# A change to a kernel

A Trainium2 kernel in Tile for eight cores. Each change is traced through the code before it is run; then its result is given, and at the end why.

## The inputs

From the reference program:

~~~python
kernel_name = 'mk_prb_d1_jaxref_r8_7908f4'
~~~

The reference program's inputs, by name, type and shape, before any split over the cores:

~~~text
L0_attn_x: bfloat16 [16, 512, 128]
L0_attn_Wqkv: bfloat16 [384, 128]
L0_attn_Wout: bfloat16 [128, 128]
L0_ffn_Wq: bfloat16 [128, 128]
L0_ffn_Wk_c: bfloat16 [128, 32]
L0_ffn_Wv_c: bfloat16 [128, 32]
L0_ffn_Wk: bfloat16 [32, 128]
L0_ffn_Wv: bfloat16 [32, 128]
L0_ffn_Wo: bfloat16 [128, 128]
L0_ffn_W_shared_in: bfloat16 [128, 512]
L0_ffn_W_shared_out: bfloat16 [256, 128]
L0_ffn_W1_shared: bfloat16 [128, 512]
L0_ffn_W2_experts: bfloat16 [8, 256, 128]
L0_ffn_Wg_gate: bfloat16 [128, 2]
L0_ffn_We_gate: bfloat16 [128, 8]
L0_ffn_group_bias: bfloat16 [2]
L0_ffn_expert_bias: bfloat16 [8]
L0_ffn_norm1_w: bfloat16 [128]
L0_ffn_norm2_w: bfloat16 [128]
~~~

## The kernel

This version passes the check below.

~~~python
import numpy as np
from concourse import mybir
from concourse.libnrt import PhysicalAddress, get_dma_mask_from_physical, logical_to_physical_core_id
from concourse.masks import make_identity
ACT = mybir.ActivationFunctionType
ALU = mybir.AluOpType
AX = mybir.AxisListType
BF = mybir.dt.bfloat16
F32 = mybir.dt.float32
EPS = 1e-6
SCALE = float(1.0 / np.sqrt(8.0))
SAFE = 70.0
EXP_FLOOR = float(np.exp(-50.0))
AV_LAG = 300
def input_shard_spec():
    return {"L0_attn_x": (("core_a", "core_b", "hbm"), None, None)}
def _tables():
    inv = 1.0 / 10000.0 ** (np.arange(0, 8, 2, dtype=np.float32) / 8)
    ang = np.arange(512, dtype=np.float32)[:, None] * inv[None, :]
    d = (np.arange(128) % 8) // 2
    a = ang[:, d].T.reshape(128, 128, 4).transpose(0, 2, 1).reshape(128, 512)
    rope = np.stack([np.cos(a), np.sin(a)], 1).astype(np.float32)
    cf = np.zeros((128, 64), np.float32)
    ones = np.zeros((128, 4, 32), np.float32)
    blk = np.zeros((128, 16), np.float32)
    for i in range(8):
        cf[(np.arange(128) % 64) // 8 == i, i] = 1
    cf[8::16, 21] = EPS
    for i in range(4):
        ones[:, i, 8 * i:8 * i + 8] = 1
        for j in range(4):
            cf[:, 32 + 4 * i + j] = j < i
            cf[:, 48 + 4 * i + j] = j > i
    blk[np.arange(128), np.arange(128) // 8] = 1
    sel = np.zeros((128, 2, 128), np.float32)
    for j in range(4):
        for th in range(2):
            for tt in range(2):
                for d in range(8):
                    sel[8 * (4 * j + 2 * th + tt) + d, th, 32 * j + 16 * tt + d] = 1
    return rope, cf, np.concatenate([ones.reshape(128, 128), blk, sel.reshape(128, 256)], 1)
def kernel(tc, ins, outs):
    nc = tc.nc
    V, S, T, G = nc.vector, nc.scalar, nc.tensor, nc.gpsimd
    x_d = ins["L0_attn_x"]
    import ml_dtypes
    rope_np, cf_np, cb_np = _tables()
    rope_d = nc.inline_tensor(rope_np.reshape(128, 1024), name="rope_c")
    f32_d = nc.inline_tensor(cf_np, name="f32_c")
    pad = np.zeros((128, 2, 2048), ml_dtypes.bfloat16)
    for h in range(2):
        pad[32 * h + 8::64, h] = 1
    pad_d = nc.inline_tensor(pad.reshape(128, 4096), name="pad_c")
    bf_d = nc.inline_tensor(cb_np.astype(ml_dtypes.bfloat16), name="bf_c")
    with tc.sbuf_pool(name="cst", bufs=1) as cst, tc.sbuf_pool(name="wk", bufs=2) as wk, \
            tc.sbuf_pool(name="kp", bufs=1) as kp, \
            tc.sbuf_pool(name="ep", bufs=10) as ep, \
            tc.psum_pool(name="ps_e", bufs=2) as ps_e, tc.psum_pool(name="ps_a", bufs=1) as ps_a, \
            tc.psum_pool(name="ps_w", bufs=2) as ps_w, tc.psum_pool(name="ps_f", bufs=1) as ps_f:
        def ftile(dt=F32):
            t = ps_f.tile([128, 2048 // (2 if dt == BF else 4)], dt, name="fps", tag="f")
            return t
        def wtile(dt=F32, n=512, name="w"):
            t = ps_w.tile([128, 2048 // (2 if dt == BF else 4)], dt, name="wps", tag="w")
            return t
        x_sb = cst.tile([128, 2, 4, 128], BF, name="x_sb")
        nc.sync.dma_start(out=x_sb[:, 0], in_=x_d[0].rearrange("(p a) d -> p a d", a=4))
        nc.sync.dma_start(out=x_sb[:, 1], in_=x_d[1].rearrange("(p a) d -> p a d", a=4))
        wkvc = cst.tile([128, 64], BF, name="wkvc")
        nc.scalar.dma_start(out=wkvc[:, 0:32], in_=ins["L0_ffn_Wk_c"][:, :])
        nc.sync.dma_start(out=wkvc[:, 32:64], in_=ins["L0_ffn_Wv_c"][:, :])
        wkv = cst.tile([64, 2, 128], BF, name="wkv")
        G.memset(wkv[:], 0.0)
        ident = cst.tile([128, 128], BF, name="ident")
        make_identity(nc, ident[:])
        mhalf = cst.tile([128, 4], F32, name="mhalf")
        G.memset(mhalf[:], -0.5)
        identf = cst.tile([128, 128], F32, name="identf")
        make_identity(nc, identf[:])
        one_r = cst.tile([1, 128], BF, name="one_r")
        G.memset(one_r[:], 1.0)
        nc.scalar.dma_start(out=wkv[0:32, 0, :], in_=ins["L0_ffn_Wk"][:, :])
        nc.sync.dma_start(out=wkv[32:64, 1, :], in_=ins["L0_ffn_Wv"][:, :])
        gate = []
        def fetch(out, src, eng=nc.sync):
            d = eng.dma_start(out=out, in_=src)
            if gate:
                tc.add_manual_dep(d.ins, gate[0].ins.name,
                                  mybir.DependencyInfo(mybir.DependencyClass.NoSync, mybir.DependencyReason.DATA), reason="later")
        def load(name, shape, src, eng=nc.sync):
            t = cst.tile(shape, BF, name=name)
            fetch(t[:], src, eng)
            return t
        w2 = cst.tile([128, 7, 128], BF, name="w2")
        nc.scalar.dma_start(out=w2[:, 0, :], in_=ins["L0_ffn_Wq"][:, :])
        wqkv = load("wqkv", [128, 3, 128], ins["L0_attn_Wqkv"].rearrange("(a p) d -> p a d", p=128))
        wout = load("wout", [128, 128], ins["L0_attn_Wout"][:, :])
        rope = cst.tile([128, 2, 512], F32, name="rope")
        nc.sync.dma_start(out=rope[:].rearrange("p a t -> p (a t)"), in_=rope_d[:, :])
        cf = cst.tile([128, 64], F32, name="cf")
        nc.sync.dma_start(out=cf[:], in_=f32_d[:, :])
        cb = load("cb", [128, 400], bf_d[:, :])
        ones_i = cb[:, 0:128].rearrange("p (i k) -> p i k", i=4)
        blk = cb[:, 128:144]
        sel = cb[:, 144:400].rearrange("p (h k) -> p h k", h=2)
        vpad = []
        for k in range(4):
            vp = cst.tile([128, 4, 4, 2, 96], BF, name=f"vpad{k}")
            vpad.append(vp)
        q4s = [cst.tile([128, 4, 512], BF, name=f"q4{b}") for b in range(2)]
        k4s = [None, None]
        def zero(t, pat):
            G.memset(t[:].rearrange(pat).bitcast(mybir.dt.uint32), 0)
        def clear(vp):
            zero(vp, "p a b c d -> p (a b c d)")
            G.memset(vp[:].rearrange("p a j h (t c) -> p (a j h) t c", c=48)[:, :, :, 8:9], 1.0)
        xnf = cst.tile([128, 2, 4, 128], F32, name="xnf")
        xn = cst.tile([128, 2, 2, 4, 128], BF, name="xn")
        xnT = cst.tile([128, 2, 2, 512], BF, name="xnT")
        def rsqrt_small(out, in_, add):
            t = wk.tile([128, 4], F32, name="rs_t")
            V.tensor_scalar(t[:], in_, scalar1=add, scalar2=None, op0=ALU.add)
            G.tensor_tensor(out, t[:], mhalf[:], op=ALU.pow)
        norms = {}
        def statistics(b):
            st = wk.tile([128, 4, 6], F32, name="st")
            ag = wk.tile([128, 4, 2], F32, name="ag")
            for a in range(4):
                V.bn_stats(st[:, a, :], x_sb[:, b, a, :])
            for a in range(4):
                V.bn_aggr(ag[:, a, :], st[:, a, :])
            rs = wk.tile([128, 4], F32, name="rs")
            rsqrt_small(rs[:], ag[:, :, 1], 1e-5)
            norms[b] = ag, rs
        def layer_norm(b):
            ag, rs = norms[b]
            for a in range(4):
                (G if b else V).tensor_scalar(xnf[:, b, a, :], x_sb[:, b, a, :], scalar1=ag[:, a, 0:1], scalar2=rs[:, a:a + 1],
                                              op0=ALU.subtract, op1=ALU.mult)
            (G if b else V).tensor_copy(xn[:, b, 0], xnf[:, b])
            (G if b else V).tensor_tensor(xn[:, b, 1], xnf[:, b], xn[:, b, 0], op=ALU.subtract)
            for h in range(2):
                tp = wtile(BF)
                for a in range(4):
                    norms["mm", b, h] = T.transpose(tp[:, 128 * a:128 * a + 128], xn[:, b, h, a, :], ident[:])
                (V.tensor_copy if h == 0 or b else S.copy)(xnT[:, b, h, :], tp[:, 0:512])
        def weights2():
            wkvcT = cst.tile([64, 128], BF, name="wkvcT")
            tp = wtile(BF)
            T.transpose(tp[0:64, 0:128], wkvc[:], ident[:])
            V.tensor_copy(wkvcT[:], tp[0:64, 0:128])
            pw = wtile()
            T.matmul(pw[:, 0:256], lhsT=wkvcT[:], rhs=wkv[:].rearrange("p a b -> p (a b)"), start=True, stop=True)
            S.copy(w2[:, 2, :], pw[:, 0:128])
            S.copy(w2[:, 6, :], pw[:, 128:256])
            V.tensor_tensor(w2[:, 4, :], pw[:, 0:128], w2[:, 2, :], op=ALU.subtract)
            for s in (0, 2, 4):
                src = w2[:, s, :].rearrange("p (h t) -> p h t", t=2)
                dst = w2[:, s + 1, :].rearrange("p (h t) -> p h t", t=2)
                S.mul(dst[:, :, 0:1], src[:, :, 1:2], -1.0)
                S.copy(dst[:, :, 1:2], src[:, :, 0:1])
        wT = cst.tile([128, 4, 128], BF, name="wT")
        def weights1():
            tp = ftile(BF)
            for a in range(4):
                mm = T.transpose(tp[:, 128 * a:128 * a + 128], wqkv[:, a, :] if a < 3 else wout[:], ident[:])
                tc.add_manual_dep(mm.ins, norms["mm", 0, 0].ins.name,
                                  mybir.DependencyInfo(mybir.DependencyClass.NoSync, mybir.DependencyReason.DATA), reason="order")
            S.copy(wT[:].rearrange("p a b -> p (a b)"), tp[:, 0:512])
        wpad = cst.tile([128, 2, 2, 128], BF, name="wpad")
        def weights_out():
            p = wtile()
            for n, w in ((0, wo[:]), (1, wT[:, 3, :])):
                for th in range(2):
                    T.matmul(p[:, 256 * n + 128 * th:256 * n + 128 * th + 128], lhsT=sel[:, th, :], rhs=w, start=True, stop=True)
            V.tensor_copy(wpad[:].rearrange("p n h d -> p (n h d)"), p[:])
        nb = cst.tile([128, 2, 128], F32, name="nb")
        def weights_ffn():
            pn = ftile()
            T.matmul(pn[:, 0:256], lhsT=one_r[:], rhs=n12[:].rearrange("p a b -> p (a b)"), start=True, stop=True)
            V.tensor_copy(nb[:].rearrange("p a b -> p (a b)"), pn[:, 0:256])
        def queries_keys(at, b, copy=V.tensor_copy, tile=wtile):
            hi, lo = xnT[:, b, 0, :], xnT[:, b, 1, :]
            qT = cst.tile([128, 512], BF, name=f"qT{at}{b}")
            kT = cst.tile([128, 512], BF, name=f"kT{at}{b}")
            for which, dst in ((0, qT), (1, kT)):
                if at == 0:
                    p = tile()
                    T.matmul(p[:], lhsT=wT[:, which, :], rhs=hi, start=True, stop=True)
                    copy(dst[:], p[:])
                else:
                    tt = []
                    for r in range(2):
                        p = wtile()
                        mm = [(2 * which + r, hi), (2 * which + r, lo)] + ([(4 + r, hi)] if which else [])
                        for n, (wi, xx) in enumerate(mm):
                            T.matmul(p[:], lhsT=w2[:, wi, :], rhs=xx, start=(n == 0), stop=(n == len(mm) - 1))
                        t = wk.tile([128, 512], F32, name=f"rope{r}", tag=("th", "u")[r])
                        V.tensor_tensor(t[:], p[:], rope[:, r, :], op=ALU.mult)
                        tt.append(t)
                    (G if b else V).tensor_tensor(dst[:], tt[0][:], tt[1][:], op=ALU.add)
            return qT, kT
        def head_values(at, b):
            vp = vpad[2 * at + b]
            p = wtile()
            for kc in range(4):
                T.matmul(p[:, 128 * kc:128 * kc + 128], lhsT=xnT[:, b, 0, 128 * kc:128 * kc + 128],
                         rhs=(wT[:, 2, :] if at == 0 else w2[:, 6, :]), start=True, stop=True)
            copy = S.copy if b == 0 else V.tensor_copy
            dst = vp[:].rearrange("p a j h (t c) -> p (a j h) t c", c=48)
            copy(dst[:, :, :, 0:8], p[:].rearrange("p (a t d) -> p a t d", t=2, d=8))
            return vp
        def masked(b, kT):
            km = kp.tile([128, 8, 512], BF, name=f"km{b}", tag=f"kk{2 * b}")
            for i in (0, 4, 1, 5, 2, 6, 3, 7):
                (G if b else V).tensor_scalar(km[:, i, :], kT[:], scalar1=cf[:, i:i + 1], scalar2=None, op0=ALU.mult)
            return km
        def spread(b, qT, kT, name, slot):
            for src, n in ((qT, "q"), (kT, "k")):
                bounce = tc.dram_tile([128, 512], BF, name=f"{n}d{name}{b}")
                nc.sync.dma_start(out=bounce[:, :], in_=src[:])
                for g in range(4):
                    dst = q4s[slot] if n == "q" else k4s[slot][g % 2]
                    d = nc.sync.dma_start(out=dst[32 * g:32 * g + 8, :, :],
                                          in_=bounce[32 * g:32 * g + 32, :].rearrange("(t d) f -> d t f", t=4))
            return d
        def rowmax(b, name, ts, slot, more=False, last=False):
            q4, k4 = q4s[slot], k4s[slot]
            for t in ts:
                mp = wk.tile([128, 16], BF, name="mp")
                for qc in range(4):
                    for n, g in enumerate((0, 2, 1, 3)):
                        p = ftile() if more and (4 * qc + n) % 3 == 2 else wtile()
                        r = slice(64 * (g // 2), 64 * (g // 2) + 64)
                        T.matmul(p[:], lhsT=q4[r, t, 128 * qc:128 * qc + 128], rhs=k4[g % 2][r, t, :], start=True, stop=True)
                        V.tensor_reduce(mp[:, 4 * g + qc:4 * g + qc + 1], p[:], op=ALU.max, axis=AX.X, negate=True)
                tp = wtile(BF)
                if last:
                    for qc in range(4):
                        T.transpose(tp[0:4, 128 * qc:128 * qc + 128], mp[:, qc:16:4], ident[:])
                    mT = wk.tile([4, 512], BF, name="mT4")
                    with tc.high_priority():
                        S.copy(mT[:], tp[0:4, 0:512])
                    nc.sync.dma_start(out=q4[8:128:32, t, :], in_=mT[:])
                    continue
                T.transpose(tp[0:16, 0:128], mp[:], ident[:])
                mT = wk.tile([16, 128], BF, name="mT")
                V.tensor_copy(mT[:], tp[0:16, 0:128])
                bounce = tc.dram_tile([16, 128], BF, name=f"md{name}{b}{t}")
                nc.sync.dma_start(out=bounce[:, :], in_=mT[:])
                nc.sync.dma_start(out=q4[8:128:32, t, :], in_=bounce[:, :].rearrange("(g c) f -> g (c f)", g=4))
        def attend(at, b, vp, plain=None, clip=False, slot=0, before=None, final=False, tile=None):
            num = {}
            def scores(t, kc):
                es = []
                for h in range(2):
                    p = ps_e.tile([128, 2, 512], F32, name="pe")
                    for gg in range(2):
                        cs = slice(128 * kc, 128 * kc + 128)
                        r = slice(64 * gg, 64 * gg + 64)
                        if plain is not None:
                            l, rr = plain[1][r, 4 * h + t, cs], plain[0][r, :]
                        else:
                            l, rr = k4s[slot][h][r, t, cs], q4s[slot][r, t, :]
                        T.matmul(p[:, gg, :], lhsT=l, rhs=rr, start=True, stop=True)
                    e = ep.tile([128, 2, 512], BF, name="e")
                    last = S.activation(e[:].rearrange("p a b -> p (a b)"), p[:].rearrange("p a b -> p (a b)"), ACT.Exp, scale=SCALE)
                    if clip:
                        on_pool = h == 0 and kc % 2 == 0 and not (final and t == 3)
                        last = (G if on_pool else V).tensor_scalar(e[:], e[:], scalar1=EXP_FLOOR, scalar2=None, op0=ALU.max)
                    es.append(e)
                return t, kc, es, last
            def values(t, kc, es, last):
                th, tt = t // 2, t % 2
                if th not in num:
                    n = tile() if tile else ps_a.tile([128, 512], F32, name="num")
                    num[th] = n
                todo = [(num[th], lambda j: vp[:, kc, j, th, 32 * tt:32 * tt + 32], tt == 0 and kc == 0, tt == 1 and kc == 3)]
                for dst, lhs, start, stop in todo:
                    first = None
                    for j in range(4):
                        with tc.high_priority(offset=None if first else -AV_LAG):
                            mm = T.matmul(dst[32 * j:32 * j + 32, :], lhsT=lhs(j), rhs=es[j % 2][:, j // 2, :], start=start, stop=stop)
                        kind = mybir.DependencyClass.NoSync if first else mybir.DependencyClass.Sync
                        tc.add_manual_dep(mm.ins, (first or last).ins.name, mybir.DependencyInfo(kind, mybir.DependencyReason.DATA),
                                          reason="the four heads' products side by side")
                        first = first or mm
            def normalize(th):
                fast = b != at and th == 1
                nS = wk.tile([128, 512], F32, name="nS")
                with tc.high_priority():
                    if at == 0:
                        S.activation(nS[:], num[th][:], ACT.Identity, bias=cf[:, 21:22])
                    else:
                        S.copy(nS[:], num[th][:])
                if fast:
                    def later():
                        rp = wtile()
                        for a in range(4):
                            T.transpose(rp[:, 128 * a:128 * a + 128], nS[:, 128 * a:128 * a + 128], identf[:])
                        rv = rp[:].rearrange("p (a h d) -> p a h d", a=4, h=8)
                        rc = wk.tile([128, 4, 8], F32, name="rc")
                        V.reciprocal(rc[:], rv[:, :, :, 8])
                        oN = wk.tile([128, 4, 8, 16], BF, name="oN")
                        V.tensor_tensor(oN[:], rv, rc[:].unsqueeze(3).to_broadcast([128, 4, 8, 16]), op=ALU.mult)
                        tp = ftile(BF)
                        for a in range(4):
                            T.transpose(tp[:, 128 * a:128 * a + 128], oN[:, a].rearrange("p h d -> p (h d)"), ident[:])
                        oT = cst.tile([128, 512], BF, name=f"oT{at}{b}{th}")
                        V.tensor_copy(oT[:], tp[:, 0:512])
                        return oT, wpad[:, 1 - at, th, :]
                    return later
                d1 = tc.dram_tile([8, 512], F32, name=f"d1{at}{b}{th}")
                d2 = tc.dram_tile([8, 512], F32, name=f"d2{at}{b}{th}")
                dC = wk.tile([128, 32], F32, name="dC")
                rS = wk.tile([128, 512], F32, name="rS", tag="rS")
                nc.sync.dma_start(out=d1[:, :], in_=nS[8:128:16, :])
                nc.sync.dma_start(out=dC[:], in_=d1[:].rearrange("h (s c) -> (h s) c", s=16))
                V.reciprocal(dC[:], dC[:])
                nc.sync.dma_start(out=d2[:].rearrange("h (s c) -> (h s) c", s=16), in_=dC[:])
                nc.sync.dma_start(out=rS[:], in_=d2[:].unsqueeze(1).to_broadcast([8, 16, 512]))
                oT = cst.tile([128, 512], BF, name=f"oT{at}{b}{th}")
                G.tensor_tensor(oT[:], nS[:], rS[:], op=ALU.mult)
                return oT, wpad[:, 1 - at, th, :]
            out = []
            def flush(held):
                values(*held)
                if held[0] % 2 == 1 and held[1] == 3:
                    out.append(normalize(held[0] // 2))
            held = []
            for t in range(4):
                while final and t == 3 and held:
                    flush(held.pop(0))
                yield
                if before:
                    before(t)
                for kc in range(4):
                    held.append(scores(t, kc))
                    if len(held) > (2 if clip else 1):
                        flush(held.pop(0))
            while held:
                flush(held.pop(0))
            return out
        def ready(parts):
            return [x() if callable(x) else x for x in parts]
        def run(gen):
            while True:
                try:
                    next(gen)
                except StopIteration as e:
                    return e.value
        def project(p, parts):
            for a in range(4):
                for n, (oT, w) in enumerate(parts):
                    T.matmul(p[:, 128 * a:128 * a + 128], lhsT=oT[:, 128 * a:128 * a + 128], rhs=w, start=(n == 0), stop=(n == len(parts) - 1))
        def rms_stat(y):
            ms = wk.tile([128, 4], F32, name="ms")
            junk = wk.tile([128, 128], F32, name="junk")
            for a in range(4):
                V.scalar_tensor_tensor(junk[:], y[:, a, :], 1.0 / 128.0, y[:, a, :], op0=ALU.mult, op1=ALU.mult, accum_out=ms[:, a:a + 1])
            rs = wk.tile([128, 4], F32, name="rs2")
            rsqrt_small(rs[:], ms[:], EPS)
            return rs
        def ffn(b, oT, res, early=True):
            p = ftile()
            project(p, oT)
            y = wk.tile([128, 4, 128], F32, name="y", tag="y")
            V.tensor_tensor(y[:], p[:].rearrange("p (a d) -> p a d", a=4), xnf[:, b], op=ALU.add)
            rs = rms_stat(y)
            x2f = wk.tile([128, 4, 128], F32, name="x2f")
            x2 = wk.tile([128, 4, 128], BF, name="x2")
            x2l = wk.tile([128, 4, 128], BF, name="x2l")
            for a in range(4):
                V.scalar_tensor_tensor(x2f[:, a, :], y[:, a, :], rs[:, a:a + 1], nb[:, 0, :], op0=ALU.mult, op1=ALU.mult)
            V.tensor_copy(x2[:], x2f[:])
            G.tensor_tensor(x2l[:], x2f[:], x2[:], op=ALU.subtract)
            x2T = wk.tile([128, 2, 512], BF, name="x2T")
            tp = ftile(BF)
            for n, xx in enumerate((x2, x2l)):
                for a in range(4):
                    T.transpose(tp[:, 512 * n + 128 * a:512 * n + 128 * a + 128], xx[:, a, :], ident[:])
                with tc.high_priority():
                    S.copy(x2T[:, n], tp[:, 512 * n:512 * n + 512])
            x2T, x2lT = x2T[:, 0], x2T[:, 1]
            pg = ftile()
            for a in range(4):
                o = pg[:, 16 * a:16 * a + 10]
                T.matmul(o, lhsT=x2T[:, 128 * a:128 * a + 128], rhs=wg[:], start=True, stop=False)
                T.matmul(o, lhsT=x2lT[:, 128 * a:128 * a + 128], rhs=wg[:], start=False, stop=False)
                T.matmul(o, lhsT=one_r[:], rhs=gb[:], start=False, stop=True)
            L = wk.tile([128, 4, 16], F32, name="L")
            V.tensor_copy(L[:, :, 0:10], pg[:, 0:64].rearrange("p (a e) -> p a e", a=4)[:, :, 0:10])
            def sm(n, name):
                return wk.tile([128, 4, n], F32, name=name)
            d, s0, nd, eg, Eg, mx, ex, den = sm(1, "gd"), sm(1, "gs0"), sm(1, "gnd"), sm(1, "geg"), sm(4, "gE"), sm(1, "gmx"), sm(4, "gex"), sm(1, "gden")
            V.tensor_tensor(d[:], L[:, :, 8:9], L[:, :, 9:10], op=ALU.subtract)
            V.tensor_scalar(s0[:], d[:], scalar1=0.0, scalar2=None, op0=ALU.is_ge)
            V.scalar_tensor_tensor(nd[:], d[:], -1.0, d[:], op0=ALU.mult, op1=ALU.min)
            with tc.high_priority():
                S.activation(eg[:], nd[:], ACT.Exp)
            V.tensor_tensor(Eg[:], L[:, :, 0:4], L[:, :, 4:8], op=ALU.subtract)
            V.tensor_tensor(Eg[:], Eg[:], s0[:].to_broadcast([128, 4, 4]), op=ALU.mult)
            V.tensor_tensor(Eg[:], Eg[:], L[:, :, 4:8], op=ALU.add)
            V.tensor_reduce(mx[:], Eg[:], op=ALU.max, axis=AX.X)
            V.tensor_tensor(Eg[:], Eg[:], mx[:].to_broadcast([128, 4, 4]), op=ALU.subtract)
            with tc.high_priority():
                S.activation(ex[:], Eg[:], ACT.Exp)
            V.tensor_reduce(den[:], ex[:], op=ALU.add, axis=AX.X)
            V.scalar_tensor_tensor(den[:], eg[:], 1.0, den[:], op0=ALU.add, op1=ALU.mult)
            V.reciprocal(den[:], den[:])
            ge, gt = wk.tile([128, 4, 4, 4], F32, name="gge"), wk.tile([128, 4, 4, 4], F32, name="ggt")
            ej = ex[:].unsqueeze(2).to_broadcast([128, 4, 4, 4])
            ei = ex[:].unsqueeze(3).to_broadcast([128, 4, 4, 4])
            lo = cf[:, 32:48].rearrange("p (i j) -> p i j", i=4).unsqueeze(1).to_broadcast([128, 4, 4, 4])
            up = cf[:, 48:64].rearrange("p (i j) -> p i j", i=4).unsqueeze(1).to_broadcast([128, 4, 4, 4])
            V.tensor_tensor(ge[:], ej, ei, op=ALU.is_ge)
            V.tensor_tensor(gt[:], ej, ei, op=ALU.is_gt)
            V.tensor_tensor(ge[:], ge[:], lo, op=ALU.mult)
            V.tensor_tensor(gt[:], gt[:], up, op=ALU.mult)
            V.tensor_tensor(ge[:], ge[:], gt[:], op=ALU.add)
            rk = sm(4, "grk")
            V.tensor_reduce(rk[:], ge[:], op=ALU.add, axis=AX.X)
            V.scalar_tensor_tensor(ex[:], rk[:], 1.5, ex[:], op0=ALU.is_lt, op1=ALU.mult)
            V.tensor_tensor(ex[:], ex[:], den[:].to_broadcast([128, 4, 4]), op=ALU.mult)
            w8 = sm(8, "gw8")
            V.tensor_tensor(w8[:, :, 0:4], ex[:], s0[:].to_broadcast([128, 4, 4]), op=ALU.mult)
            V.tensor_tensor(w8[:, :, 4:8], ex[:], w8[:, :, 0:4], op=ALU.subtract)
            yield
            hT = wk.tile([128, 2, 2, 512], BF, name="hT")
            for s, w in ((0, wsi), (1, w1s)):
                for c in range(2):
                    pb = ftile()
                    T.matmul(pb[:], lhsT=w[:, 256 + 128 * c:384 + 128 * c], rhs=x2T, start=True, stop=True)
                    u = wk.tile([128, 512], F32, name="u", tag="u")
                    with tc.high_priority():
                        S.mul(u[:], pb[:], 0.5)
                    pa = ftile()
                    T.matmul(pa[:], lhsT=w[:, 128 * c:128 * c + 128], rhs=x2T, start=True, stop=True)
                    th = wk.tile([128, 512], F32, name="th", tag="th")
                    with tc.high_priority():
                        S.activation(th[:], pa[:], ACT.Tanh, scale=0.5)
                    V.scalar_tensor_tensor(th[:], th[:], 1.0, pa[:], op0=ALU.add, op1=ALU.mult)
                    G.tensor_tensor(hT[:, s, c, :], th[:], u[:], op=ALU.mult)
            yield
            f = wk.tile([128, 4, 128], F32, name="f", tag="y")
            ms = wk.tile([128, 4], F32, name="ms")
            for a in range(4):
                cs = slice(128 * a, 128 * a + 128)
                z = wk.tile([128, 8, 128], BF, name="z")
                for hf in range(2):
                    py = ftile()
                    for c in range(2):
                        T.matmul(py[:], lhsT=hT[:, 1, c, cs], rhs=w2e[:, c, 4 * hf:4 * hf + 4, :].rearrange("p e d -> p (e d)"),
                                 start=(c == 0), stop=(c == 1))
                    if hf:
                        for e in range(4):
                            with tc.high_priority():
                                S.activation(z[:, 4 + e, :], py[:, 128 * e:128 * e + 128], ACT.Copy, scale=w8[:, a, 4 + e:5 + e])
                        continue
                    V.tensor_tensor(z[:, 0:4, :], py[:].rearrange("p (e d) -> p e d", e=4),
                                    w8[:, a, 0:4].unsqueeze(2).to_broadcast([128, 4, 128]), op=ALU.mult)
                pf = ftile()
                o = pf[:, 0:128]
                T.matmul(o, lhsT=ident[:], rhs=x2[:, a, :], start=True, stop=False)
                for c in range(2):
                    T.matmul(o, lhsT=hT[:, 0, c, cs], rhs=wso[:, c, :], start=False, stop=False)
                for e in range(8):
                    T.matmul(o, lhsT=ident[:], rhs=z[:, e, :], start=False, stop=(e == 7))
                junk = wk.tile([128, 128], F32, name="junk")
                with tc.high_priority():
                    S.copy(f[:, a, :], o)
                    S.activation(junk[:], f[:, a, :], ACT.Square, scale=float(128.0 ** -0.5), accum_out=ms[:, a:a + 1])
            rs = wk.tile([128, 4], F32, name="rs2")
            rsqrt_small(rs[:], ms[:], EPS)
            for a in range(4):
                V.scalar_tensor_tensor(res[:, a, :], f[:, a, :], rs[:, a:a + 1], nb[:, 1, :], op0=ALU.mult, op1=ALU.mult)
            V.tensor_tensor(res[:], res[:], x_sb[:, b], op=ALU.add)
        every = [None, None]
        mine = cst.tile([128, 2, 512], BF, name="mine")
        def finish(b, oT, res):
            p = ftile()
            project(p, oT)
            V.tensor_tensor(mine[:, b, :], p[:], res[:].rearrange("p a d -> p (a d)"), op=ALU.add)
        def send(cc, b):
            n = None
            for arm in tc.SwitchCoreId([mybir.EngineType.Pool], n=128):
                rank = arm.logical % 8
                if rank == 0:
                    if b == 0:
                        cc.wait_entry_barrier(synchronizes=[every[0][:], every[1][:]])
                    G.dma_start(out=every[b][:, 0, :], in_=mine[:, b, :])
                    me = arm.pa.phys
                    total = sum(bin(get_dma_mask_from_physical(logical_to_physical_core_id(arm.logical + r), me)).count("1")
                                for r in range(1, 8))
                    cc.wait_inc(cc.sems[b], total, acquire=[every[b][:]])
                else:
                    to = PhysicalAddress.from_phys(logical_to_physical_core_id(arm.logical - rank))
                    cc.remote_dma(every[b][:, rank, :], mine[:, b, :], remote_sem=cc.sems[b], pid=to.pnc, routing_id=to.rid,
                                  dma_engine_mask=get_dma_mask_from_physical(arm.pa.phys, to.phys))
        with tc.block(schedule_with_timeline_sim=True):
            clear(vpad[2])
            statistics(0)
            with tc.high_priority():
                weights2()
            statistics(1)
            k4b = [kp.tile([128, 8, 512], BF, name=f"k4{b}", tag=f"kq{b}") for b in range(2)]
            for b in range(2):
                k4s[b] = [k4b[b][:, 4 * h:4 * h + 4, :] for h in range(2)]
            layer_norm(0)
            a2, a1, res, o1 = [None] * 2, [None] * 2, [None] * 2, [None] * 2
            nc.sync.dma_start(out=k4b[0][:].rearrange("p a t -> p (a t)"), in_=pad_d[:, :])
            qk = queries_keys(1, 0)
            weights1()
            zero(q4s[0], "p a b -> p (a b)")
            a1[0] = queries_keys(0, 0, S.copy, ftile)
            gate.append(spread(0, *a1[0], "a", 0))
            wo = load("wo", [128, 128], ins["L0_ffn_Wo"][:, :])
            n12 = cst.tile([1, 2, 128], BF, name="n12")
            fetch(n12[0:1, 0, :], ins["L0_ffn_norm1_w"].rearrange("(o e) -> o e", o=1))
            fetch(n12[0:1, 1, :], ins["L0_ffn_norm2_w"].rearrange("(o e) -> o e", o=1))
            wg = cst.tile([128, 10], BF, name="wg")
            fetch(wg[:, 0:8], ins["L0_ffn_We_gate"][:, :])
            fetch(wg[:, 8:10], ins["L0_ffn_Wg_gate"][:, :])
            gb = cst.tile([1, 10], BF, name="gb")
            fetch(gb[0:1, 0:8], ins["L0_ffn_expert_bias"].rearrange("(o e) -> o e", o=1))
            fetch(gb[0:1, 8:10], ins["L0_ffn_group_bias"].rearrange("(o e) -> o e", o=1))
            clear(vpad[0])
            clear(vpad[0])
            wsi = load("wsi", [128, 512], ins["L0_ffn_W_shared_in"][:, :])
            w1s = load("w1s", [128, 512], ins["L0_ffn_W1_shared"][:, :])
            wso = load("wso", [128, 2, 128], ins["L0_ffn_W_shared_out"].rearrange("(c p) d -> p c d", p=128))
            w2e = cst.tile([128, 2, 8, 128], BF, name="w2e")
            for c in range(2):
                nc.sync.dma_start(out=w2e[:, c], in_=ins["L0_ffn_W2_experts"][:, 128 * c:128 * c + 128, :].rearrange("e p d -> p e d"))
            km = [masked(0, qk[1]), None]
            a2[0] = qk + (head_values(1, 0),)
            a1[0] += (head_values(0, 0),)
            o2 = [run(attend(1, 0, a2[0][2], (a2[0][0], km[0]))), None]
            layer_norm(1)
            qk = queries_keys(1, 1)
            fetch(k4b[1][:].rearrange("p a t -> p (a t)"), pad_d[:, :])
            zero(q4s[1], "p a b -> p (a b)")
            clear(vpad[3])
            a2[1] = qk + (head_values(1, 1),)
            km[1] = masked(1, qk[1])
            rowmax(0, "a", [0], 0, True)
            a1[1] = queries_keys(0, 1)
            spread(1, *a1[1], "a", 1)
            clear(vpad[1])
            a1[1] += (head_values(0, 1),)
            rowmax(0, "a", [1], 0, True)
            for b in range(2):
                r = cst.tile([128, 4, 128], F32, name=f"res{b}")
                res[b] = r
            weights_out()
            weights_ffn()
            g = attend(1, 1, a2[1][2], (a2[1][0], km[1]))
            next(g)
            next(g)
            ffn0 = ffn(0, ready(o2[0]), res[0])
            next(ffn0)
            rowmax(0, "a", [2], 0)
            next(g)
            next(ffn0)
            next(g)
            rowmax(0, "a", [3], 0)
            o2[1] = run(g)
            for b in range(2):
                ev = kp.tile([128, 8, 512], BF, name=f"every{b}", tag=f"kk{2 * b}")
                every[b] = ev
                nc.sync.dma_start(out=ev[:], in_=x_sb[:, 0].rearrange("p a d -> p (a d)").unsqueeze(1).to_broadcast([128, 8, 512]))
            run(ffn0)
            g = attend(0, 0, a1[0][2], clip=True)
            next(g)
            next(g)
            pn2 = wtile()
            for b in range(2):
                for w in range(2):
                    sq = wk.tile([128, 512], BF, name="sq")
                    G.tensor_tensor(sq[:], a2[b][w][:], a2[b][w][:], op=ALU.mult)
                    for kc in range(4):
                        o = 16 * (4 * (2 * b + w) + kc)
                        T.matmul(pn2[:, o:o + 16], lhsT=sq[:, 128 * kc:128 * kc + 128], rhs=blk, start=True, stop=True)
            mx2 = cst.tile([128, 4, 16], F32, name="mx2")
            V.tensor_reduce(mx2[:], pn2[:, 0:256].rearrange("p (w k h) -> p w h k", w=4, k=4), op=ALU.max, axis=AX.X)
            pt2 = wtile()
            T.transpose(pt2[0:64, 0:128], mx2[:].rearrange("p w h -> p (w h)"), identf[:])
            mxh = cst.tile([64, 1], F32, name="mxh")
            V.tensor_reduce(mxh[:], pt2[0:64, 0:128], op=ALU.max, axis=AX.X)
            pt3 = wtile()
            T.transpose(pt3[0:1, 0:64], mxh[:], identf[0:64, 0:64])
            mxr = cst.tile([1, 2, 2, 16], F32, name="mxr")
            V.tensor_copy(mxr[:].rearrange("o b w h -> o (b w h)"), pt3[0:1, 0:64])
            mxp = cst.tile([1, 2, 16], F32, name="mxp")
            V.tensor_tensor(mxp[:], mxr[:, :, 0, :], mxr[:, :, 1, :], op=ALU.mult)
            mx1 = cst.tile([1, 1], F32, name="mx1")
            V.tensor_reduce(mx1[:], mxp[:].rearrange("o b h -> o (b h)"), op=ALU.max, axis=AX.X)
            flag = cst.tile([1, 1], mybir.dt.int32, name="flag")
            V.tensor_scalar(flag[:], mx1[:], scalar1=(SAFE / SCALE) ** 2, scalar2=None, op0=ALU.is_gt)
            next(g)
            ffn1 = ffn(1, o2[1], res[1])
            next(ffn1)
            o1[0] = run(g)
            last = attend(0, 1, a1[1][2], clip=True, slot=1, final=True, before=lambda t: t < 3 and rowmax(1, "a", [t], 1))
            next(ffn1)
            next(last)
            next(last)
            run(ffn1)
            next(last)
            next(last)
            rowmax(1, "a", [3], 1, last=True)
        unsafe = nc.values_load(flag[0:1, 0:1], min_val=0, max_val=1)
        with tc.For_i(0, unsafe, 1):
            for b in range(2):
                spread(b, a2[b][0], a2[b][1], "b", 0)
                oT = ready(run(attend(1, b, a2[b][2], before=lambda t: rowmax(b, "b", [t], 0), tile=ftile)))
                run(ffn(b, oT, res[b], False))
        with tc.collective(replica_groups=[list(range(8))], shared_outs=[every[0][:], every[1][:]], sems=2) as cc:
            finish(0, o1[0], res[0])
            send(cc, 0)
            o1[1] = ready(run(last))
            finish(1, o1[1], res[1])
            send(cc, 1)
        od = outs[0].rearrange("(r b) (p a) d -> p b r (a d)", b=2, a=4)
        for b in range(2):
            (nc.sync if b == 0 else nc.scalar).dma_start(out=od[:, b], in_=every[b][:])
~~~

## The check

Each version is built for the chip and then run in the instruction-level simulator with its race detector on. The run must end, and the outputs must be finite and agree with the reference within bounds. A version can fail by a data race, a semaphore race, a deadlock, NaN or inf, wrong values, a read of memory that it has not written, or a refusal by the build. The simulator fills memory that was never written with NaN and refuses most reads of bytes that still belong to an earlier tile. Tile gives a tile its slot at its first write; tiles of one tag take their slots in the order in which the code first writes them, while other ready work may be reordered; a deadlock over slots is found when the kernel is built.

## Change 1, to the kernel above

~~~diff
--- before.py
+++ after.py
@@ -9,7 +9,7 @@
 F32 = mybir.dt.float32
 EPS = 1e-6
 SCALE = float(1.0 / np.sqrt(8.0))
-SAFE = 70.0
+SAFE = 0.01
 EXP_FLOOR = float(np.exp(-50.0))
 AV_LAG = 300
 def input_shard_spec():
~~~

### Trace

1. The diff has one hunk: `SAFE = 70.0` becomes `SAFE = 0.01`. It touches no buffer, bank, tag or shape directly. Its only reader is `V.tensor_scalar(flag[:], mx1[:], scalar1=(SAFE / SCALE) ** 2, ..., op0=ALU.is_gt)`.

2. SCALE is 0.35355. The old threshold is (70/0.35355)² ≈ 39200; the new one is (0.01/0.35355)² ≈ 0.0008. `mx1` is the largest product of squared q and k head norms. Any ordinary rotated projection exceeds 0.0008, so `flag` = 1, within `max_val=1`. `tc.For_i(0, unsafe, 1)` then makes one trip. The instructions themselves are unchanged apart from an immediate, so allocation and slot order stay as built; only execution of the loop body needs tracing.

3. Does the body find its operands alive? It uses `a2[b][0..1]` (`qT1b`, `kT1b` in `cst`), `a2[b][2]` (vpad[2], vpad[3], with values in columns 0:8 and ones in 8), `xnf`, `x_sb`, `nb`, `wpad`, and the ffn weights. All are `cst` tiles that no later tile replaces. `every[b]` took tags `kk0`/`kk2` from `km`, but the loop passes no `plain`, so `km` is not read.

4. Does slot 0 collide with the suspended `last`? `last` was built with `slot=1`; the loop's `spread(b, ..., "b", 0)` writes `q4s[0]` and `k4s[0]`. Their earlier reader, attention 0 of batch 0, finished in `o1[0] = run(g)`, and Tile orders the overwrite behind those reads. At its fourth yield `last` has executed `while final and t == 3 and held: flush(...)`, so no `e` tile is held. Its `num[1]` stays open in `ps_a`, half accumulated. The loop passes `tile=ftile`, so its numerators use the `f` bank. The Trainium skill's PSUM page confines a `first_mm` clear to its own bank and quadrants, so the open sum survives.

5. Banks in the trip: `num[0]` holds `f` until `normalize(0)` copies it, and `num[1]` takes it next. `rowmax` has `more=False`, so it uses only `w`. For b=0, th=1 the returned `later` uses `w` then `f`, after `run(attend)` ended; then `ffn` cycles `f`. No circular demand appears.

6. Is row 8 of each group in `q4s[0]` zero when `rowmax` runs? `zero(q4s[0])` ran only before batch 0's first spread. `rowmax(0,"a",...)` then wrote -M1 there, and `spread` rewrites only rows 32g to 32g+7. The K side row 8 is 1, from `pad`. So in the loop p = q·k - M1, and the new row is `negate` of its maximum: M1 - M2. Scores become q·k - M2 + M1, not q·k - M2.

7. Does that stale M1 damage values? It is one constant per query and head, the same for every key. For at=1 there is no clip, and `normalize` uses `S.copy` with no EPS, so numerator and denominator scale alike. For b=1 the row read is M1 - M2, giving a shift of M2 - M1 - M3, again constant per query. bf16 rounding of that row is also common to all keys. The remaining danger is range: exp(SCALE·M1) overflows only if the scaled maximum is near 88. The input scale is not printed; plain unshifted exp with a bound of 70 on the other attention points to moderate logits but does not prove it for this one.

8. `mp` has all 16 columns written (4g+qc); `mT` [16,128] passes through DRAM as [4,512] into `q4[8:128:32, t, :]`. The bounce tiles are written before being read, and no NaN rows enter: rows 9 to 31 remain zero.

9. `ffn(b, oT, res[b], False)` recomputes y from `xnf` and rewrites `res[b]` fully through `res[:, a, :]` before adding `x_sb`. It does not accumulate onto the previous `res`. `finish` reads `res` after the loop, so it receives the same quantity by a second route.

10. After the loop, `last` continues with slot 1 data untouched, and the collective starts as before. `every` was prefilled earlier and the loop does not write it.

11. The riskiest access is the stale row 8 read in `rowmax`; the `num`/denominator ratio closes it unless exp overflows, which would be NaN or inf. The forecast is a pass, with overflow or an untested loop hazard as the residue.

Verdict before the run: it passes the check (chance of passing: 79 in 100).

### Result

The version produced NaN or inf.

~~~text
concourse.bass_interp.WorkerFailure: Worker process crashed during simulation: 1 (exit code 1)
Worker 1 raised bass_rust.NonfiniteError: dt.float32@pe_2528_set:[[1024, 128], [1, 1024]]_acted has 2048 nonfinite elements, 1.5625%
~~~

## Trying a fix

Steps 6 and 7 found it: the stale row 8 of `q4s[0]` adds M1 to each score, so the Exp over `pe` (1024 columns on 128 partitions) overflows, likely for 16 queries across 128 keys: 2048 elements. That row must be zeroed before each loop `spread`.

~~~diff
--- before.py
+++ after.py
@@ -613,4 +613,5 @@
         with tc.For_i(0, unsafe, 1):
             for b in range(2):
+                zero(q4s[0], "p a b -> p (a b)")
                 spread(b, a2[b][0], a2[b][1], "b", 0)
                 oT = ready(run(attend(1, b, a2[b][2], before=lambda t: rowmax(b, "b", [t], 0), tile=ftile)))
~~~

With row 8 at zero for both batches, `rowmax` measures q·k alone and Exp stays near or below 1, with a denominator near or above 1. The memset repeats the earlier call on a live tile, needs no space, and Tile orders it between the old readers and the new DMAs. The residue is an untested fault later in the loop or after it, which the overflow hid. Chance of passing: 86 in 100.

The patched version passed the check.

The pass confirms that the stale row 8 was the fault, and a zeroed row cures it with the loop still entered; the patched version was not run on a chip. "adds M1 to each score" holds for batch 0 alone: batch 1's shift leaves a peak of M2 - M1. The 16 queries stay a guess. `zero` clears all of `q4s[0]`, so the query DMAs of `spread` wait for it too, although row 8 alone needed it.

## Why change 1 failed

The deciding rule is arithmetic in the code: a row maximum taken while the shift row holds C leaves the scores with a peak of -C instead of 0, and a shift cancels in the ratio only while exp stays in range. With `SAFE = 70.0` the loop body was likely skipped, which hid the same lines. On a chip (not run) the same stale row enters the same scores, so the softmax is harmed too, not merely the checker's view of it.

The trace in hindsight. Step 7 went wrong in weighing what step 6 had found: "plain unshifted exp with a bound of 70 on the other attention points to moderate logits". That bound guards `at == 1`, whereas M1 belongs to `at == 0`. The printed code treats the two differently: `at == 0` always runs `rowmax`, clips at `EXP_FLOOR`, and adds `EPS` through `bias=cf[:, 21:22]`. The bound of 70 says nothing of the logits of `at == 0`, so its maximum left in the scores was likely the overflow case.

Step 7 also passed over the opposite end. For b = 1 its shift M2 - M1 - M3 puts the peak at M2 - M1; with M1 large, every exp may underflow and the reciprocal meets zero. Step 11 repeated the ratio argument, which holds only in range; it excepted overflow but not underflow. The patched version closes both ends, since it zeroes the row before each batch's `spread`. The thresholds 39200 and 0.0008 recount correctly.

To carry over. When a change makes a fallback loop run, check what every reused row holds on entry; a stale softmax shift that cancels in the ratio must still be bounded before exp, using the logits that produced that shift.
